# Retimed epilogue steps on the tensor engine and a new order of the scalar engine's per-item work in a three-layer graph network

A Trainium2 kernel in raw Bass, reviewed for correctness before it was run.

## The reference

~~~python
import numpy as np
import jax
import jax.numpy as jnp
def _softmax(x, axis=-1):
    return jax.nn.softmax(x, axis=axis)
def _gelu(x):
    return jax.nn.gelu(x, approximate=True)
def _silu(x):
    return jax.nn.silu(x)
def _sigmoid(x):
    return jax.nn.sigmoid(x)
def _layernorm(x, axis=-1, eps=1e-05):
    m = jnp.mean(x, axis=axis, keepdims=True)
    v = jnp.var(x, axis=axis, keepdims=True)
    return (x - m) / jnp.sqrt(v + eps)
def _scatter_add(tgt, idx, src, axis=0):
    return tgt.at[idx].add(src)
def _segment_sum(src, seg, n):
    return jax.ops.segment_sum(src, seg, n)
kernel_name = 'mk_adj_preln_d1_adj_r2_b7f4cd'
def setup_inputs(seed: int=0):
    np.random.seed(seed)
    _w = jnp.asarray
    def _rec_inputs():
        import jax
        import jax.numpy as jnp
        _gk = jax.random.key(seed)
        x = -0.0005207 + 1.001 * jax.random.normal(jax.random.fold_in(_gk, 1), (4096, 128), jnp.float32)
        _a = jax.random.bernoulli(jax.random.fold_in(_gk, 2), 0.00195312, (4096, 4096))
        _a = jnp.logical_or(_a, jnp.swapaxes(_a, -1, -2))
        _a = jnp.logical_or(_a, jnp.eye(4096, dtype=bool))
        _af = _a.astype(jnp.float32)
        adj = _af
        return (x, adj)
    x, adj = _rec_inputs()
    def _L0_gnn_setup():
        import jax, jax.numpy as jnp
        import numpy as np
        N = 4096
        EMB = 128
        EDGE_P = 0.004
        LN_EPS = 1e-05
        def _layernorm(h, g, b):
            mu = jnp.mean(h, axis=-1, keepdims=True)
            var = jnp.mean(jnp.square(h - mu), axis=-1, keepdims=True)
            return (h - mu) * jax.lax.rsqrt(var + LN_EPS) * g + b
        key = jax.random.key(seed)
        ks = jax.random.split(key, 10)
        x = jax.random.normal(ks[0], (N, EMB), dtype=jnp.float32)
        adj = (jax.random.uniform(ks[1], (N, N)) < EDGE_P).astype(jnp.float32)
        adj = jnp.fill_diagonal(adj, 1.0, inplace=False)
        s = 1.0 / np.sqrt(EMB)
        W1 = jax.random.normal(ks[2], (EMB, EMB), dtype=jnp.float32) * s
        b1 = jax.random.normal(ks[3], (EMB,), dtype=jnp.float32) * s
        W2 = jax.random.normal(ks[4], (EMB, EMB), dtype=jnp.float32) * s
        b2 = jax.random.normal(ks[5], (EMB,), dtype=jnp.float32) * s
        W3 = jax.random.normal(ks[6], (EMB, EMB), dtype=jnp.float32) * s
        b3 = jax.random.normal(ks[7], (EMB,), dtype=jnp.float32) * s
        ones = jnp.ones((EMB,), jnp.float32)
        zeros = jnp.zeros((EMB,), jnp.float32)
        return {'x': x, 'adj': adj, 'W1': W1, 'b1': b1, 'W2': W2, 'b2': b2, 'W3': W3, 'b3': b3, 'g1': ones, 'be1': zeros, 'g2': ones, 'be2': zeros, 'g3': ones, 'be3': zeros}
    _L0_gnn_all = _L0_gnn_setup()
    _L0_gnn_in = {k: v for k, v in _L0_gnn_all.items() if k in ('W1', 'b1', 'W2', 'b2', 'W3', 'b3', 'g1', 'be1', 'g2', 'be2', 'g3', 'be3')}
    del _L0_gnn_all
    return {'x': x, 'adj': adj, 'L0_gnn_W1': _L0_gnn_in['W1'], 'L0_gnn_b1': _L0_gnn_in['b1'], 'L0_gnn_W2': _L0_gnn_in['W2'], 'L0_gnn_b2': _L0_gnn_in['b2'], 'L0_gnn_W3': _L0_gnn_in['W3'], 'L0_gnn_b3': _L0_gnn_in['b3'], 'L0_gnn_g1': _L0_gnn_in['g1'], 'L0_gnn_be1': _L0_gnn_in['be1'], 'L0_gnn_g2': _L0_gnn_in['g2'], 'L0_gnn_be2': _L0_gnn_in['be2'], 'L0_gnn_g3': _L0_gnn_in['g3'], 'L0_gnn_be3': _L0_gnn_in['be3']}
def reference(x, adj, L0_gnn_W1, L0_gnn_b1, L0_gnn_W2, L0_gnn_b2, L0_gnn_W3, L0_gnn_b3, L0_gnn_g1, L0_gnn_be1, L0_gnn_g2, L0_gnn_be2, L0_gnn_g3, L0_gnn_be3):
    import jax
    import jax.numpy as jnp
    def _L0_gnn_ref(x, adj, W1, b1, W2, b2, W3, b3, g1, be1, g2, be2, g3, be3):
        import jax, jax.numpy as jnp
        import numpy as np
        N = 4096
        EMB = 128
        EDGE_P = 0.004
        LN_EPS = 1e-05
        def _layernorm(h, g, b):
            mu = jnp.mean(h, axis=-1, keepdims=True)
            var = jnp.mean(jnp.square(h - mu), axis=-1, keepdims=True)
            return (h - mu) * jax.lax.rsqrt(var + LN_EPS) * g + b
        dinv = jnp.sum(adj, axis=-1) ** (-0.5)
        A = adj * dinv[:, None] * dinv[None, :]
        h1 = x @ W1 + b1
        n1 = _layernorm(jax.nn.relu(A @ h1) + h1, g1, be1)
        h2 = n1 @ W2 + b2
        n2 = _layernorm(jax.nn.relu(A @ h2) + n1, g2, be2)
        h3 = n2 @ W3 + b3
        n3 = _layernorm(jax.nn.relu(A @ h3) + n2, g3, be3)
        return n3
    h = jnp.maximum(_layernorm(x, axis=-1), 0.0)
    x = x + _L0_gnn_ref(h, adj, L0_gnn_W1, L0_gnn_b1, L0_gnn_W2, L0_gnn_b2, L0_gnn_W3, L0_gnn_b3, L0_gnn_g1, L0_gnn_be1, L0_gnn_g2, L0_gnn_be2, L0_gnn_g3, L0_gnn_be3)
    return x
_drawn_inputs = setup_inputs
def setup_inputs(seed=0):
    import zlib
    import numpy as np
    out = dict(_drawn_inputs(seed))
    spreads = {'L0_gnn_g1': (1.0, 0.2),
     'L0_gnn_be1': (0.0, 0.1),
     'L0_gnn_g2': (1.0, 0.2),
     'L0_gnn_be2': (0.0, 0.1),
     'L0_gnn_g3': (1.0, 0.2),
     'L0_gnn_be3': (0.0, 0.1)}
    factors = {}
    for name, (base, spread) in spreads.items():
        noise = np.random.default_rng([zlib.crc32(name.encode()), seed]).standard_normal(out[name].shape)
        drawn = base * np.exp(spread * noise) if base else spread * noise
        out[name] = jnp.asarray(drawn.astype(out[name].dtype))
    for name, factor in factors.items():
        out[name] = (out[name] * factor).astype(out[name].dtype)
    return out
~~~

## The kernel before

This version passed the check below.

~~~python
from contextlib import ExitStack
import concourse.bass as bass
from concourse import mybir
FP32 = mybir.dt.float32
FP16 = mybir.dt.float16
FP8 = mybir.dt.float8e4
FP8W = mybir.dt.float8e5
I32 = mybir.dt.int32
ALU = mybir.AluOpType
ACT = mybir.ActivationFunctionType
AX = mybir.AxisListType
P = 128
N = 4096
E = 128
T = N // P
CW = 512
NC = N // CW
TC = CW // P
LAYERS = 3
EPS = 1e-5
HS_SCALE = 4096.0
UNIT = 2048
UPB = N // UNIT
UNITS = T * UPB
SLOTS = 4
NA = 6
PRO_BANK, SYM_BANK = 6, 7
XPARTS = 4
DIGITS = 8
GROUPS = []
_used = DIGITS + 1
for _k in range(T):
    _need = _k // TC + 1
    if _used + _need > DIGITS:
        GROUPS.append([])
        _used = 0
    GROUPS[-1].append((_k, _used))
    _used += _need
GROUP_ENDS = {g[-1][0]: n for n, g in enumerate(GROUPS)}
GROUP_STARTS = {g[0][0]: n for n, g in enumerate(GROUPS)}
FIRST_DIGIT = {k: d for g in GROUPS for k, d in g}
ITEMS = [(l, c, c * TC, TC) for l in range(LAYERS) for c in range(NC)]
_l, _c, _t, _n = ITEMS.pop()
ITEMS += [(_l, _c, _t, _n // 2), (_l, _c - 2, _t + _n // 2, _n // 2)]
LAST = 2 * NC
PACE, N_LAG, H_LAG = 12, 23, 26
WIDE = 4
FIRST_AT = [0] * NA + [(q - NA + 1) * T for q in range(NA, NC)]
FIRST_AT += [(NC - NA + max(WIDE, q - NC + 1)) * T for q in range(NC, LAST)]
FIRST_AT += [FIRST_AT[-1] + max(2, q - LAST + 1) * T for q in range(LAST, len(ITEMS))]
BACK_AT = []
for _q, _f in enumerate(FIRST_AT):
    BACK_AT.append(max(_f + 3, BACK_AT[-1] + (PACE if _q < LAST else 4) if BACK_AT else 0))
RUNS = [[0]]
for _q in range(1, LAST):
    if BACK_AT[_q] > BACK_AT[_q - 1] + H_LAG:
        RUNS.append([])
    RUNS[-1].append(_q)
EV_EXACT = 0
EV_SYM = EV_EXACT + UNITS
EV_LO = EV_SYM + len(GROUPS)
EV_END = EV_LO + LAYERS * T
_NORM = ["y", "stats", "moments", "variance", "rstd", "centred"]
_NEXT = ["n_transposed", "nT_copied", "projected", "h", "h_kept", "h_scaled", "hs_stored"]
_LAYER = ["row_transposed", "rowT_copied", "summed", "dinv_fetched", "residual_fetched", "scaled"]
STEPS = ([["dinv_fetched"] + _NORM + ["n"] + _NEXT]
         + [_LAYER + _NORM + ["gained", "n"] + _NEXT] * (LAYERS - 1)
         + [_LAYER + _NORM + ["gained", "n", "result"]])
def tile_begins(stage, i):
    return i * len(STEPS[stage]) + (1 + T * sum(len(STEPS[s]) for s in range(stage)))
def after(stage, i, step):
    return tile_begins(stage, i) + (STEPS[stage].index(step) + 1)
def general_sync(nc, sp, m):
    for stage in range(LAYERS + 1):
        with sp.Fori(0, T) as i:
            sp.wait_ge(m.step, tile_begins(stage, i))
            if stage:
                sp.dma_start(m.row[:, :], m.adj[bass.ts(i, P), :]).then_inc(m.row_in, 16)
            if stage in (0, LAYERS):
                sp.dma_start(m.xt[:, :], m.x[bass.ts(i, P), :]).then_inc(m.x_in, 16)
            if stage == LAYERS:
                sp.wait_ge(m.step, after(stage, i, "result"))
                sp.dma_start(m.out[bass.ts(i, P), :], m.result[:, :]).then_inc(m.stored, 16)
    sp.wait_ge(m.stored, 16 * T)
def general_tensor(nc, pe, m):
    for stage in range(LAYERS + 1):
        with pe.Fori(0, T) as i:
            if stage:
                pe.wait_ge(m.row_in, (i + (stage - 1) * T + 1) * 16)
                for k in range(T):
                    last = nc.tensor.transpose(m.bank[k // TC][:, (k % TC) * P:(k % TC + 1) * P],
                                               m.row[:, k * P:(k + 1) * P], m.ident[:, :])
                last.then_inc(m.step, 1)
                pe.wait_ge(m.step, after(stage, i, "rowT_copied"))
                for k in range(T):
                    last = nc.tensor.matmul(m.bank[0][:, 0:E], m.rowT[:, k, :], m.hs[(stage - 1) % 2][:, k, :],
                                            start=(k == 0), stop=(k == T - 1))
                last.then_inc(m.step, 1)
            if stage < LAYERS:
                pe.wait_ge(m.step, after(stage, i, "n"))
                nc.tensor.transpose(m.bank[1][:, 0:P], m.n[:, :], m.ident[:, :]).then_inc(m.step, 1)
                pe.wait_ge(m.step, after(stage, i, "nT_copied"))
                nc.tensor.matmul(m.bank[2][:, 0:E], m.nT[:, :], m.w[:, stage, :], start=True,
                                 stop=True).then_inc(m.step, 1)
def general_scalar(nc, act, m):
    for stage in range(LAYERS + 1):
        with act.Fori(0, T) as i:
            if stage:
                act.wait_ge(m.step, after(stage, i, "row_transposed"))
                for c in range(NC):
                    last = nc.scalar.activation(m.rowT[:, c * TC:(c + 1) * TC, :], m.tiles(m.bank[c][:, :]), ACT.Copy)
                last.then_inc(m.step, 1)
            if stage < LAYERS:
                act.wait_ge(m.step, after(stage, i, "n_transposed"))
                nc.scalar.activation(m.nT[:, :], m.bank[1][:, 0:P], ACT.Copy).then_inc(m.step, 1)
def general_pool(nc, pool, m):
    for stage in range(LAYERS + 1):
        with pool.Fori(0, T) as i:
            pool.wait_ge(m.step, after(stage, i, "moments"))
            nc.gpsimd.tensor_tensor(m.var[:, :], m.mv[:, 1:2], m.eps[:, :], ALU.add).then_inc(m.step, 1)
            pool.wait_ge(m.step, after(stage, i, "variance"))
            nc.gpsimd.tensor_tensor(m.rstd[:, :], m.var[:, :], m.mhalf[:, 0:1], ALU.pow).then_inc(m.step, 1)
def general_vector(nc, dve, m):
    def carry():
        nc.vector.memset(m.carrier[:, :], 0.0)
    nc.vector.memset(m.eps[:, :], EPS).then_inc(m.step, 1)
    for stage in range(LAYERS + 1):
        with dve.Fori(0, T) as i:
            def then(ins, step):
                ins.then_inc(m.step, 1)
                dve.wait_ge(m.step, after(stage, i, step))
            if stage:
                dve.wait_ge(m.step, after(stage, i, "summed"))
                carry()
                then(nc.vector.tensor_copy(m.dinv_i[:, :], m.dinv[:, bass.ds(i, 1)]), "dinv_fetched")
                carry()
                then(nc.vector.tensor_copy(m.res_i[:, :], m.res[:, bass.ds(i, 1), :]), "residual_fetched")
                then(nc.vector.tensor_scalar(m.y[:, :], m.bank[0][:, 0:E], m.dinv_i[:, :], 0.0, ALU.mult, ALU.max),
                     "scaled")
                then(nc.vector.tensor_tensor(m.y[:, :], m.y[:, :], m.res_i[:, :], ALU.add), "y")
            else:
                dve.wait_ge(m.x_in, (i + 1) * 16)
                dve.wait_ge(m.step, tile_begins(stage, i))
                carry()
                then(nc.vector.tensor_copy(m.dinv_i[:, :], m.dinv[:, bass.ds(i, 1)]), "dinv_fetched")
                then(nc.vector.tensor_copy(m.y[:, :], m.xt[:, :]), "y")
            then(nc.vector.bn_stats(m.st[:, :], m.y[:, :]), "stats")
            carry()
            then(nc.vector.bn_aggr(m.mv[:, :], m.st[:, :]), "moments")
            dve.wait_ge(m.step, after(stage, i, "rstd"))
            then(nc.vector.tensor_scalar(m.y[:, :], m.y[:, :], m.mv[:, 0:1], m.rstd[:, :], ALU.subtract, ALU.mult),
                 "centred")
            if stage:
                then(nc.vector.tensor_tensor(m.y[:, :], m.y[:, :], m.g[:, stage - 1, :], ALU.mult), "gained")
                then(nc.vector.tensor_tensor(m.n[:, :], m.y[:, :], m.be[:, stage - 1, :], ALU.add), "n")
            else:
                then(nc.vector.tensor_scalar(m.n[:, :], m.y[:, :], 0.0, None, ALU.max), "n")
            if stage < LAYERS:
                dve.wait_ge(m.step, after(stage, i, "projected"))
                then(nc.vector.tensor_tensor(m.h[:, :], m.bank[2][:, 0:E], m.b[:, stage, :], ALU.add), "h")
                kept = m.n if stage else m.h
                carry()
                then(nc.vector.tensor_copy(m.res[:, bass.ds(i, 1), :], kept[:, :]), "h_kept")
                then(nc.vector.tensor_scalar(m.h[:, :], m.h[:, :], m.dinv_i[:, :], None, ALU.mult), "h_scaled")
                carry()
                then(nc.vector.tensor_copy(m.hs[stage % 2][:, bass.ds(i, 1), :], m.h[:, :]), "hs_stored")
            else:
                dve.wait_ge(m.x_in, (i + T + 1) * 16)
                then(nc.vector.tensor_tensor(m.result[:, :], m.n[:, :], m.xt[:, :], ALU.add), "result")
def build(nc, x, adj, w, b, g, be, out):
    x_v = x.rearrange("(t p) e -> p t e", p=P)
    out_v = out.rearrange("(t p) e -> p t e", p=P)
    adj_v = adj.rearrange("(t p) n -> t p n", p=P)
    ctx = ExitStack()
    with ctx:
        def sb(name, shape, dt):
            return ctx.enter_context(nc.sbuf_tensor(name, shape, dt))
        def sem(name):
            return ctx.enter_context(nc.semaphore(name))
        adj8 = sb("adj8", [P, T, N], FP8)
        stage = sb("stage", [P, SLOTS * UNIT], FP32)
        nres = sb("nres", [P, T, E], FP32)
        hs_a = sb("hs_a", [P, T, 2, E], FP16)
        ident = sb("ident", [P, P], FP32)
        wplus = sb("wplus", [P, DIGITS, P], FP8W)
        wminus = sb("wminus", [P, DIGITS, P], FP8W)
        zeros = sb("zeros", [P, P], FP8W)
        w_sb = sb("w_sb", [P, LAYERS, E], FP32)
        b_bc = sb("b_bc", [P, LAYERS, E], FP32)
        g_bc = sb("g_bc", [P, LAYERS, E], FP32)
        be_bc = sb("be_bc", [P, LAYERS, E], FP32)
        junk = sb("junk", [P, 2, UNIT], FP8)
        evidence = sb("evidence", [P, EV_END], FP32)
        rs_part = sb("rs_part", [P, T, UPB], FP32)
        rowsum = sb("rowsum", [P, T], FP32)
        dinv = sb("dinv", [P, T], FP32)
        dinv_in = sb("dinv_in", [P, T], FP32)
        dinv_out = sb("dinv_out", [P, T], FP32)
        mhalf = sb("mhalf", [P, TC], FP32)
        ones = sb("ones", [P, 1], FP32)
        st0 = sb("st0", [P, TC, 6], FP32)
        mv0 = sb("mv0", [P, TC, 2], FP32)
        var0 = sb("var0", [P, TC], FP32)
        rstd0 = sb("rstd0", [P, T], FP32)
        st = sb("st", [P, TC, 6], FP32)
        mv = sb("mv", [P, 2, TC, 2], FP32)
        vare = sb("vare", [P, 2, TC], FP32)
        rstd = sb("rstd", [P, 2, TC], FP32)
        nmean = sb("nmean", [P, 2, TC], FP32)
        nmr = sb("nmr", [P, 2, TC], FP32)
        ev_sum = sb("ev_sum", [P, 1], FP32)
        clean = sb("clean", [1, 1], I32)
        x_sb = adj8[:, T - 4:T, :].rearrange("p a n -> p (a n)").bitcast(FP32).rearrange("p (t e) -> p t e", e=E)
        xT = adj8[:, T - 5:T - 4, :].rearrange("p a n -> p (a n)").bitcast(FP32).rearrange("p (s n) -> p s n", n=CW)
        hs_b = stage[:, 0:N].bitcast(FP16).rearrange("p (t h e) -> p t h e", h=2, e=E)
        xb = stage[:, 0:N].rearrange("p (t e) -> p t e", e=E)
        def epi(n):
            return stage[:, N + 2 * n * CW:N + 2 * (n + 1) * CW].rearrange("p (s n) -> p s n", n=CW)
        reluT, nT, yb, hb = epi(0), epi(1), epi(2), epi(3)
        hs_of = [hs_a, hs_b, hs_a]
        bank = [ctx.enter_context(nc.psum_tensor(f"bank{i}", [P, CW], FP32)) for i in range(NC)]
        def tiles(ap):
            return ap.rearrange("p (t e) -> p t e", e=E)
        x_in = [sem(f"x_in{i}") for i in range(XPARTS)]
        params_in = sem("params_in")
        x_again = sem("x_again")
        slot_in = [sem(f"slot_in{i}") for i in range(SLOTS)]
        ident_0 = sem("ident_0")
        ident_ok = sem("ident_ok")
        const_ok = sem("const_ok")
        converted = sem("converted")
        checked = sem("checked")
        pool_step = sem("pool_step")
        dinv_ok = sem("dinv_ok")
        dout_ok = sem("dout_ok")
        stat0 = sem("stat0")
        mv0_ok = sem("mv0_ok")
        rstd0_ok = sem("rstd0_ok")
        relu0_ok = sem("relu0_ok")
        xT_ps = sem("xT_ps")
        xT_ok = sem("xT_ok")
        h1_ps = sem("h1_ps")
        h1_ok = sem("h1_ok")
        hi1_ok = sem("hi1_ok")
        lo1_ok = sem("lo1_ok")
        sym_ps = sem("sym_ps")
        sym_read = sem("sym_read")
        acc_done = sem("acc_done")
        relu_ok = sem("relu_ok")
        back_ps = sem("back_ps")
        y_ok = sem("y_ok")
        stat_ok = sem("stat_ok")
        mv_ok = sem("mv_ok")
        rstd_ok = sem("rstd_ok")
        nmean_ok = sem("nmean_ok")
        z_ok = sem("z_ok")
        zg_ok = sem("zg_ok")
        n_ok = sem("n_ok")
        nT_ps = sem("nT_ps")
        nT_ok = sem("nT_ok")
        h_ps = sem("h_ps")
        h_ok = sem("h_ok")
        hi_ok = sem("hi_ok")
        lo_ok = sem("lo_ok")
        xb_ok = sem("xb_ok")
        ev_step = sem("ev_step")
        ev_ps = sem("ev_ps")
        clean_ok = sem("clean_ok")
        out_done = sem("out_done")
        class General:
            pass
        m = General()
        taken = [0]
        def room(cols):
            first = taken[0]
            taken[0] += cols
            return adj8[:, :, :].rearrange("p t n -> p (t n)").bitcast(FP32)[:, first:taken[0]]
        m.x, m.adj, m.out = x, adj, out
        m.row = room(N)
        m.rowT = room(N).rearrange("p (t n) -> p t n", n=P)
        m.hs = [room(N).rearrange("p (t n) -> p t n", n=E) for _ in range(2)]
        m.xt, m.y, m.res_i, m.n, m.nT, m.h, m.result = (room(E) for _ in range(7))
        m.dinv_i, m.var, m.rstd, m.eps, m.carrier = (room(1) for _ in range(5))
        m.st, m.mv = room(6), room(2)
        m.res, m.dinv, m.ident, m.mhalf = nres, dinv, ident, mhalf
        m.w, m.b, m.g, m.be, m.bank, m.tiles = w_sb, b_bc, g_bc, be_bc, bank, tiles
        m.step = sem("general_step")
        m.row_in = sem("general_row_in")
        m.x_in = sem("general_x_in")
        m.stored = sem("general_stored")
        def unless_clean(eng):
            eng.wait_ge(clean_ok, 1)
            verdict = eng.alloc_register()
            eng.reg_load(verdict, clean[0:1, 0:1])
            return eng.If_eq(verdict, 0)
        block = ctx.enter_context(nc.Block())
        @block.sync
        def _(sp):
            for u in range(UNITS):
                s = u % SLOTS
                if u >= SLOTS:
                    sp.wait_ge(converted, u - SLOTS + 1)
                    sp.wait_ge(checked, u - SLOTS + 1)
                c0 = (u % UPB) * UNIT
                sp.dma_start(stage[:, s * UNIT:(s + 1) * UNIT],
                             adj_v[u // UPB, :, c0:c0 + UNIT]).then_inc(slot_in[s], 16)
            sp.wait_ge(acc_done, 2 * NC)
            sp.dma_start(xb, x_v).then_inc(x_again, 16)
            for q in range(LAST, len(ITEMS)):
                _, _, t0, nt = ITEMS[q]
                sp.wait_ge(n_ok, q + 1)
                sp.dma_start(out_v[:, t0:t0 + nt, :], nres[:, t0:t0 + nt, :]).then_inc(out_done, 16)
            sp.wait_ge(out_done, 16 * (len(ITEMS) - LAST))
            with unless_clean(sp):
                general_sync(nc, sp, m)
        @block.gpsimd
        def _(pool):
            steps = [0]
            def chain(ins):
                steps[0] += 1
                ins.then_inc(pool_step, 1)
                pool.wait_ge(pool_step, steps[0])
            nc.gpsimd.memset(ident[:, :], 0.0).then_inc(ident_0, 1)
            nc.gpsimd.memset(mhalf[:, :], -0.5)
            nc.gpsimd.memset(ones[:, :], 1.0)
            pool.wait_ge(ident_0, 1)
            nc.gpsimd.affine_select(out=ident[:, :], in_=ident[:, :], compare_op=ALU.not_equal, fill=1.0,
                                    base=0, pattern=[[-1, P]], channel_multiplier=1).then_inc(ident_ok, 1)
            pool.wait_ge(ident_ok, 1)
            def rstd_of_x(i):
                pool.wait_ge(mv0_ok, i + 1)
                chain(nc.gpsimd.tensor_scalar(var0[:, :], mv0[:, :, 1], EPS, None, ALU.add))
                nc.gpsimd.tensor_tensor(rstd0[:, i * TC:(i + 1) * TC], var0[:, :], mhalf[:, :],
                                        ALU.pow).then_inc(rstd0_ok, 1)
            rstd_of_x(0)
            for k in range(T):
                if k % TC == 0 and k // TC + 1 < NC:
                    rstd_of_x(k // TC + 1)
                pool.wait_ge(converted, UPB * (k + 1))
                chain(nc.gpsimd.tensor_tensor(rowsum[:, k:k + 1], rs_part[:, k, 0:1], rs_part[:, k, 1:2], ALU.add))
                chain(nc.gpsimd.tensor_tensor(dinv[:, k:k + 1], rowsum[:, k:k + 1], mhalf[:, 0:1], ALU.pow))
                nc.gpsimd.tensor_scalar(dinv_in[:, k:k + 1], dinv[:, k:k + 1], HS_SCALE, None,
                                        ALU.mult).then_inc(dinv_ok, 1)
            nc.gpsimd.tensor_scalar(dinv_out[:, :], dinv[:, :], 1.0 / HS_SCALE, None, ALU.mult).then_inc(dout_ok, 1)
            def shift(q):
                l, _, t0, nt = ITEMS[q]
                pool.wait_ge(zg_ok, q + 1)
                nc.gpsimd.tensor_tensor(nres[:, t0:t0 + nt, :], tiles(yb[:, q % 2, :])[:, 0:nt, :],
                                        be_bc[:, l:l + 1, :].to_broadcast([P, nt, E]), ALU.add).then_inc(n_ok, 1)
            for q in range(len(ITEMS)):
                l, _, _, nt = ITEMS[q]
                if q == LAST:
                    pool.wait_ge(x_again, 16)
                    nc.gpsimd.tensor_tensor(xb, xb, be_bc[:, LAYERS - 1:LAYERS, :].to_broadcast([P, T, E]),
                                            ALU.add).then_inc(xb_ok, 1)
                pool.wait_ge(mv_ok, q + 1)
                if q >= 2:
                    pool.wait_ge(z_ok, q - 1)
                chain(nc.gpsimd.tensor_scalar(vare[:, q % 2, 0:nt], mv[:, q % 2, 0:nt, 1], EPS, None, ALU.add))
                last = nc.gpsimd.tensor_tensor(rstd[:, q % 2, 0:nt], vare[:, q % 2, 0:nt], mhalf[:, 0:nt], ALU.pow)
                if q < LAST:
                    chain(last)
                    pool.wait_ge(nmean_ok, q + 1)
                    last = nc.gpsimd.tensor_tensor(nmr[:, q % 2, :], nmean[:, q % 2, :], rstd[:, q % 2, :], ALU.mult)
                last.then_inc(rstd_ok, 1)
                if q < LAST:
                    shift(q)
            with unless_clean(pool):
                general_pool(nc, pool, m)
        @block.scalar
        def _(act):
            tx = T // XPARTS
            for i in range(XPARTS):
                act.dma_start(x_sb[:, i * tx:(i + 1) * tx, :], x_v[:, i * tx:(i + 1) * tx, :]).then_inc(x_in[i], 16)
                if i == 0:
                    for l in range(LAYERS):
                        act.dma_start(w_sb[:, l, :], w[l]).then_inc(params_in, 16)
                        act.dma_start(b_bc[:, l, :], b[l].partition_broadcast(P)).then_inc(params_in, 16)
                        act.dma_start(g_bc[:, l, :], g[l].partition_broadcast(P)).then_inc(params_in, 16)
                        act.dma_start(be_bc[:, l, :], be[l].partition_broadcast(P)).then_inc(params_in, 16)
            def convert(u):
                s, k, c0 = u % SLOTS, u // UPB, (u % UPB) * UNIT
                act.wait_ge(slot_in[s], 16 * (u // SLOTS + 1))
                if k == T - 5:
                    act.wait_ge(h1_ps, NC)
                if k == T - 4:
                    act.wait_ge(xT_ps, NC)
                nc.scalar.activation(adj8[:, k, c0:c0 + UNIT], stage[:, s * UNIT:(s + 1) * UNIT], ACT.Copy,
                                     accum_out=rs_part[:, k, u % UPB:u % UPB + 1],
                                     saturate=False).then_inc(converted, 1)
            def copy_xT(i):
                act.wait_ge(xT_ps, i + 1)
                if i >= 2:
                    act.wait_ge(h1_ps, i - 1)
                nc.scalar.activation(xT[:, i % 2, :], bank[PRO_BANK][:, :], ACT.Copy).then_inc(xT_ok, 1)
            def high_1(k):
                act.wait_ge(dinv_ok, k + 1)
                act.wait_ge(h1_ok, k // TC + 1)
                nc.scalar.activation(hs_a[:, k, 0, :], nres[:, k, :], ACT.Copy,
                                     scale=dinv_in[:, k:k + 1]).then_inc(hi1_ok, 1)
            def read_sym(n):
                act.wait_ge(sym_ps, n + 1)
                nc.scalar.activation(bank[SYM_BANK][:, :], bank[SYM_BANK][:, :], ACT.Abs,
                                     accum_out=evidence[:, EV_SYM + n:EV_SYM + n + 1]).then_inc(sym_read, 1)
            copy_xT(0)
            for k in range(T):
                convert(UPB * k)
                if k:
                    high_1(k - 1)
                convert(UPB * k + 1)
                if k % TC == 1 and k // TC + 1 < NC:
                    copy_xT(k // TC + 1)
                if k and k - 1 in GROUP_ENDS:
                    read_sym(GROUP_ENDS[k - 1])
            high_1(T - 1)
            read_sym(len(GROUPS) - 1)
            def relu_out(q):
                _, bk, _, nt = ITEMS[q]
                act.wait_ge(acc_done, q + 1)
                if q == 0:
                    act.wait_ge(checked, UNITS)
                if q >= 2:
                    act.wait_ge(back_ps, q - 1)
                nc.scalar.activation(reluT[:, q % 2, 0:nt * P], bank[bk][:, 0:nt * P], ACT.Relu).then_inc(relu_ok, 1)
            def standardise(q):
                act.wait_ge(rstd_ok, q + 1)
                y = tiles(yb[:, q % 2, :])
                for t in range(TC):
                    last = nc.scalar.activation(y[:, t, :], y[:, t, :], ACT.Identity, bias=nmr[:, q % 2, t:t + 1],
                                                scale=rstd[:, q % 2, t:t + 1])
                last.then_inc(z_ok, 1)
            def copy_nT(q):
                act.wait_ge(nT_ps, q + 1)
                if q >= 2:
                    act.wait_ge(h_ps, q - 1)
                nc.scalar.activation(nT[:, q % 2, :], bank[ITEMS[q][1]][:, :], ACT.Copy).then_inc(nT_ok, 1)
            def high(q):
                l, _, t0, nt = ITEMS[q]
                act.wait_ge(h_ok, q + 1)
                for t in range(nt):
                    k = t0 + t
                    last = nc.scalar.activation(hs_of[l + 1][:, k, 0, :], tiles(hb[:, q % 2, :])[:, t, :], ACT.Copy,
                                                scale=dinv_in[:, k:k + 1])
                last.then_inc(hi_ok, 1)
            for run in RUNS:
                ahead = 2 if run[0] == 0 else 1
                for q in run[:ahead]:
                    relu_out(q)
                for q in range(run[0], run[-1] + 3):
                    if q - 2 in run:
                        high(q - 2)
                    if q in run:
                        standardise(q)
                    if q + ahead in run:
                        relu_out(q + ahead)
                    if q - 1 in run:
                        copy_nT(q - 1)
            for q in range(LAST, len(ITEMS)):
                relu_out(q)
            with unless_clean(act):
                general_scalar(nc, act, m)
        @block.vector
        def _(dve):
            def check(u):
                s = u % SLOTS
                dve.wait_ge(slot_in[s], 16 * (u // SLOTS + 1))
                if u >= 2:
                    dve.wait_ge(checked, u - 1)
                src = stage[:, s * UNIT:(s + 1) * UNIT]
                nc.vector.scalar_tensor_tensor(out=junk[:, u % 2, :], in0=src, scalar=1.0, in1=src,
                                               op0=ALU.is_equal, op1=ALU.not_equal,
                                               accum_out=evidence[:, EV_EXACT + u:EV_EXACT + u + 1],
                                               saturate=False).then_inc(checked, 1)
            def norm_x(i):
                if i % (NC // XPARTS) == 0:
                    dve.wait_ge(x_in[i // (NC // XPARTS)], 16)
                for t in range(TC):
                    last = nc.vector.bn_stats(st0[:, t, :], x_sb[:, i * TC + t, :])
                last.then_inc(stat0, 1)
                dve.wait_ge(stat0, i + 1)
                if i:
                    dve.wait_ge(rstd0_ok, i)
                for t in range(TC):
                    last = nc.vector.bn_aggr(mv0[:, t, :], st0[:, t, :])
                last.then_inc(mv0_ok, 1)
                dve.wait_ge(mv0_ok, i + 1)
                for t in range(TC):
                    xt = x_sb[:, i * TC + t, :]
                    last = nc.vector.tensor_scalar(xt, xt, mv0[:, t, 0:1], 0.0, ALU.subtract, ALU.max)
                last.then_inc(relu0_ok, 1)
            def h_1(i):
                dve.wait_ge(h1_ps, i + 1)
                dve.wait_ge(rstd0_ok, i + 1)
                for t in range(TC):
                    k = i * TC + t
                    last = nc.vector.scalar_tensor_tensor(out=nres[:, k, :], in0=tiles(bank[PRO_BANK][:, :])[:, t, :],
                                                          scalar=rstd0[:, k:k + 1], in1=b_bc[:, 0, :],
                                                          op0=ALU.mult, op1=ALU.add)
                last.then_inc(h1_ok, 1)
            def low_1(k):
                dve.wait_ge(hi1_ok, k + 1)
                nc.vector.scalar_tensor_tensor(out=hs_a[:, k, 1, :], in0=nres[:, k, :], scalar=dinv_in[:, k:k + 1],
                                               in1=hs_a[:, k, 0, :], op0=ALU.mult, op1=ALU.subtract,
                                               accum_out=evidence[:, EV_LO + k:EV_LO + k + 1]).then_inc(lo1_ok, 1)
            dve.wait_ge(ident_ok, 1)
            nc.vector.memset(zeros[:, :], 0.0)
            for d in range(DIGITS):
                nc.vector.tensor_scalar(wplus[:, d, :], ident[:, :], float(4 ** d), None, ALU.mult, saturate=False)
                last = nc.vector.tensor_scalar(wminus[:, d, :], ident[:, :], -float(4 ** d), None, ALU.mult,
                                               saturate=False)
            last.then_inc(const_ok, 1)
            check(0)
            check(1)
            norm_x(0)
            for k in range(T):
                if k:
                    check(UPB * k)
                    low_1(k - 1)
                    check(UPB * k + 1)
                else:
                    dve.wait_ge(params_in, 16 * 4 * LAYERS)
                    h_1(0)
                if k % TC == 0 and k // TC + 1 < NC:
                    norm_x(k // TC + 1)
                if k % TC == 2 and k // TC + 1 < NC:
                    h_1(k // TC + 1)
            low_1(T - 1)
            dve.wait_ge(dout_ok, 1)
            def residual(q):
                l, bk, t0, nt = ITEMS[q]
                dve.wait_ge(back_ps, q + 1)
                if 2 <= q < LAST:
                    dve.wait_ge(n_ok, q - 1)
                y = tiles(yb[:, q % 2, :])
                for t in range(nt):
                    k = t0 + t
                    last = nc.vector.scalar_tensor_tensor(out=y[:, t, :], in0=tiles(bank[bk][:, :])[:, t, :],
                                                          scalar=dinv_out[:, k:k + 1], in1=nres[:, k, :],
                                                          op0=ALU.mult, op1=ALU.add)
                last.then_inc(y_ok, 1)
                dve.wait_ge(y_ok, q + 1)
                for t in range(nt):
                    last = nc.vector.bn_stats(st[:, t, :], y[:, t, :])
                last.then_inc(stat_ok, 1)
                dve.wait_ge(stat_ok, q + 1)
                if q >= 2:
                    dve.wait_ge(rstd_ok, q - 1)
                for t in range(nt):
                    last = nc.vector.bn_aggr(mv[:, q % 2, t, :], st[:, t, :])
                last.then_inc(mv_ok, 1)
                if q < LAST:
                    dve.wait_ge(mv_ok, q + 1)
                    nc.vector.tensor_scalar(nmean[:, q % 2, :], mv[:, q % 2, :, 0], -1.0, None,
                                            ALU.mult).then_inc(nmean_ok, 1)
            def gain(q):
                l, _, _, nt = ITEMS[q]
                y = tiles(yb[:, q % 2, :])[:, 0:nt, :]
                dve.wait_ge(z_ok, q + 1)
                nc.vector.tensor_tensor(y, y, g_bc[:, l:l + 1, :].to_broadcast([P, nt, E]), ALU.mult).then_inc(zg_ok, 1)
            def result(q):
                _, _, t0, nt = ITEMS[q]
                y = tiles(yb[:, q % 2, :])
                dve.wait_ge(rstd_ok, q + 1)
                for t in range(nt):
                    last = nc.vector.tensor_scalar(y[:, t, :], y[:, t, :], mv[:, q % 2, t, 0:1],
                                                   rstd[:, q % 2, t:t + 1], ALU.subtract, ALU.mult)
                last.then_inc(z_ok, 1)
                gain(q)
                dve.wait_ge(zg_ok, q + 1)
                dve.wait_ge(xb_ok, 1)
                nc.vector.tensor_tensor(nres[:, t0:t0 + nt, :], y[:, 0:nt, :], xb[:, t0:t0 + nt, :],
                                        ALU.add).then_inc(n_ok, 1)
            def bias(q):
                l, bk, _, nt = ITEMS[q]
                dve.wait_ge(h_ps, q + 1)
                nc.vector.tensor_tensor(tiles(hb[:, q % 2, :]), tiles(bank[bk][:, :]),
                                        b_bc[:, l + 1:l + 2, :].to_broadcast([P, nt, E]), ALU.add).then_inc(h_ok, 1)
            def low(q):
                l, _, t0, nt = ITEMS[q]
                hs = hs_of[l + 1]
                dve.wait_ge(h_ok, q + 1)
                dve.wait_ge(hi_ok, q + 1)
                for t in range(nt):
                    k = t0 + t
                    ev = EV_LO + (l + 1) * T + k
                    last = nc.vector.scalar_tensor_tensor(out=hs[:, k, 1, :], in0=tiles(hb[:, q % 2, :])[:, t, :],
                                                          scalar=dinv_in[:, k:k + 1], in1=hs[:, k, 0, :],
                                                          op0=ALU.mult, op1=ALU.subtract,
                                                          accum_out=evidence[:, ev:ev + 1])
                last.then_inc(lo_ok, 1)
            for run in RUNS:
                for q in range(run[0], run[-1] + 3):
                    if q in run:
                        residual(q)
                    if q - 2 in run:
                        bias(q - 2)
                    if q - 1 in run:
                        gain(q - 1)
                    if q - 2 in run:
                        low(q - 2)
            dve.wait_ge(lo_ok, LAST)
            dve.wait_ge(sym_read, len(GROUPS))
            nc.vector.tensor_scalar(evidence[:, EV_LO:EV_END], evidence[:, EV_LO:EV_END], 0.0, None,
                                    ALU.mult).then_inc(ev_step, 1)
            dve.wait_ge(ev_step, 1)
            nc.vector.tensor_reduce(ev_sum[:, :], evidence[:, :], AX.X, ALU.add).then_inc(ev_step, 1)
            for q in range(LAST, len(ITEMS)):
                residual(q)
                result(q)
                if q == LAST + 2:
                    dve.wait_ge(ev_ps, 1)
                    nc.vector.tensor_scalar(clean[:, :], bank[NC - 1][0:1, 0:1], 0.0, None,
                                            ALU.is_equal).then_inc(clean_ok, 1)
            with unless_clean(dve):
                dve.wait_ge(out_done, 16 * (len(ITEMS) - LAST))
                general_vector(nc, dve, m)
        @block.tensor
        def _(pe):
            def transpose_x(i):
                pe.wait_ge(relu0_ok, i + 1)
                if i:
                    pe.wait_ge(h1_ok, i)
                for t in range(TC):
                    last = nc.tensor.transpose(bank[PRO_BANK][:, t * P:(t + 1) * P], x_sb[:, i * TC + t, :], ident[:, :])
                last.then_inc(xT_ps, 1)
            def project_x(i):
                pe.wait_ge(xT_ok, i + 1)
                for t in range(TC):
                    last = nc.tensor.matmul(bank[PRO_BANK][:, t * E:(t + 1) * E], xT[:, i % 2, t * P:(t + 1) * P],
                                            w_sb[:, 0, :], start=True, stop=True)
                last.then_inc(h1_ps, 1)
            def symmetry(k):
                pe.wait_ge(converted, UPB * (k + 1))
                if k in GROUP_STARTS:
                    if GROUP_STARTS[k]:
                        pe.wait_ge(sym_read, GROUP_STARTS[k])
                    nc.tensor.matmul(bank[SYM_BANK][:, :], zeros[:, :], adj8[:, 0, 0:CW],
                                     start=True, stop=False)
                for j0 in range(0, k + 1, TC):
                    d = FIRST_DIGIT[k] + j0 // TC
                    j1 = min(j0 + TC, k + 1)
                    for j in range(j0, j1):
                        nc.tensor.matmul(bank[SYM_BANK][:, (j - j0) * P:(j - j0 + 1) * P],
                                         adj8[:, j, k * P:(k + 1) * P], wplus[:, d, :], start=False, stop=False)
                    last = nc.tensor.matmul(bank[SYM_BANK][:, 0:(j1 - j0) * P], wminus[:, d, :],
                                            adj8[:, k, j0 * P:j1 * P], start=False,
                                            stop=(k in GROUP_ENDS and j1 == k + 1))
                if k in GROUP_ENDS:
                    last.then_inc(sym_ps, 1)
            def accumulate(qs, k):
                hs = hs_of[ITEMS[qs[0]][0]]
                for part in range(2):
                    for q in qs:
                        _, bk, t0, nt = ITEMS[q]
                        last = nc.tensor.matmul(bank[bk][:, 0:nt * P], hs[:, k, part, :],
                                                adj8[:, k, t0 * P:(t0 + nt) * P],
                                                start=(k == 0 and part == 0), stop=(k == T - 1 and part == 1))
                        if k == T - 1 and part == 1:
                            last.then_inc(acc_done, 1)
            def back(q):
                _, bk, _, nt = ITEMS[q]
                pe.wait_ge(relu_ok, q + 1)
                for t in range(nt):
                    last = nc.tensor.transpose(bank[bk][:, t * P:(t + 1) * P], reluT[:, q % 2, t * P:(t + 1) * P],
                                               ident[:, :])
                last.then_inc(back_ps, 1)
            def transpose_n(q):
                _, bk, t0, nt = ITEMS[q]
                pe.wait_ge(n_ok, q + 1)
                for t in range(nt):
                    last = nc.tensor.transpose(bank[bk][:, t * P:(t + 1) * P], nres[:, t0 + t, :], ident[:, :])
                last.then_inc(nT_ps, 1)
            def project(q):
                l, bk, _, nt = ITEMS[q]
                pe.wait_ge(nT_ok, q + 1)
                for t in range(nt):
                    last = nc.tensor.matmul(bank[bk][:, t * E:(t + 1) * E], nT[:, q % 2, t * P:(t + 1) * P],
                                            w_sb[:, l + 1, :], start=True, stop=True)
                last.then_inc(h_ps, 1)
            pe.wait_ge(ident_ok, 1)
            transpose_x(0)
            pe.wait_ge(params_in, 16 * 4 * LAYERS)
            project_x(0)
            pe.wait_ge(const_ok, 1)
            for k in range(T):
                if k:
                    pe.wait_ge(lo1_ok, k)
                    accumulate(range(NA), k - 1)
                if k % TC == 1 and k // TC + 1 < NC:
                    transpose_x(k // TC + 1)
                symmetry(k)
                if k % TC == 1 and k // TC + 1 < NC:
                    project_x(k // TC + 1)
            pe.wait_ge(lo1_ok, T)
            accumulate(range(NA), T - 1)
            due = {}
            for q in range(len(ITEMS) - 1):
                due.setdefault(BACK_AT[q], []).append((back, q))
                if q < LAST:
                    due.setdefault(BACK_AT[q] + N_LAG, []).append((transpose_n, q))
                    due.setdefault(BACK_AT[q] + H_LAG, []).append((project, q))
            g = 0
            def products(qs, k):
                nonlocal g
                accumulate(qs, k)
                for _ in qs:
                    g += 1
                    for step, q in due.pop(g, ()):
                        step(q)
            for q in range(NA, NC):
                if q == PRO_BANK:
                    pe.wait_ge(h1_ok, NC)
                if q == SYM_BANK:
                    pe.wait_ge(sym_read, len(GROUPS))
                for k in range(T):
                    products([q], k)
            for e in range(NC):
                pe.wait_ge(lo_ok, e + 1)
                for k in range(e * TC, (e + 1) * TC):
                    if e:
                        products(list(range(NC, NC + min(e, WIDE))), k)
                if e < WIDE:
                    for k in range((e + 1) * TC):
                        products([NC + e], k)
            for q in range(NC + WIDE, LAST):
                for k in range(T):
                    products([q], k)
            for k in range(T):
                if k % TC == 0:
                    pe.wait_ge(lo_ok, NC + k // TC + 1)
                products([LAST, LAST + 1], k)
            for q in range(LAST + 2, len(ITEMS)):
                if q == LAST + 3:
                    pe.wait_ge(ev_step, 2)
                    nc.tensor.matmul(bank[NC - 1][0:1, 0:1], ev_sum[:, :], ones[:, :], start=True,
                                     stop=True).then_inc(ev_ps, 1)
                if ITEMS[q][1] == NC - 1:
                    pe.wait_ge(clean_ok, 1)
                if q == len(ITEMS) - 1:
                    pe.wait_ge(y_ok, q - 2)
                for k in range(T):
                    products([q], k)
            assert not due, due
            back(len(ITEMS) - 1)
            with unless_clean(pe):
                general_tensor(nc, pe, m)
_PARAMS = ["W", "b", "g", "be"]
def kernel(**inputs):
    import numpy as _np
    import concourse.bacc as _bacc
    from concourse import mybir as _mybir
    from concourse.bass_utils import run_bass_kernel_spmd as _run
    nc = _bacc.Bacc("TRN2", target_bir_lowering=False, num_devices=1)
    arrays, aps = {}, {}
    for name in ["x", "adj"] + [f"L0_gnn_{p}{l + 1}" for p in _PARAMS for l in range(LAYERS)]:
        a = _np.ascontiguousarray(inputs[name])
        arrays[f"in_{name}"] = a
        aps[name] = nc.dram_tensor(f"in_{name}", a.shape, _mybir.dt.from_np(a.dtype), kind="ExternalInput").ap()
    out = nc.dram_tensor("out_0", (N, E), _mybir.dt.float32, kind="ExternalOutput").ap()
    w, b, g, be = ([aps[f"L0_gnn_{p}{l + 1}"] for l in range(LAYERS)] for p in _PARAMS)
    build(nc, aps["x"], aps["adj"], w, b, g, be, out)
    r = _run(nc, [arrays], core_ids=[0])
    return r.results[0]["out_0"]
~~~

## The change

The change spaces the per-item epilogue steps (transpose back, transpose of the normalised rows, projection) further apart among the tensor engine's products, so that the other engines have time to finish before their results are needed. When an item would start after its predecessor's second transpose, it is moved past that predecessor's projection and opens a new run. On the scalar engine, the Relu evacuation of a coming item goes first in its trip if that item's products are due by then. Otherwise it goes last, after the copy that the projection waits for.

~~~diff
--- before.py
+++ after.py
@@ -42,16 +42,19 @@
 ITEMS = [(l, c, c * TC, TC) for l in range(LAYERS) for c in range(NC)]
 _l, _c, _t, _n = ITEMS.pop()
 ITEMS += [(_l, _c, _t, _n // 2), (_l, _c - 2, _t + _n // 2, _n // 2)]
 LAST = 2 * NC
-PACE, N_LAG, H_LAG = 12, 23, 26
+PACE, N_LAG, H_LAG = 14, 23, 28
 WIDE = 4
 FIRST_AT = [0] * NA + [(q - NA + 1) * T for q in range(NA, NC)]
 FIRST_AT += [(NC - NA + max(WIDE, q - NC + 1)) * T for q in range(NC, LAST)]
 FIRST_AT += [FIRST_AT[-1] + max(2, q - LAST + 1) * T for q in range(LAST, len(ITEMS))]
 BACK_AT = []
 for _q, _f in enumerate(FIRST_AT):
-    BACK_AT.append(max(_f + 3, BACK_AT[-1] + (PACE if _q < LAST else 4) if BACK_AT else 0))
+    _at = max(_f + 3, BACK_AT[-1] + (PACE if _q < LAST else 4) if BACK_AT else 0)
+    if 0 < _q < LAST and BACK_AT[-1] + N_LAG <= _at:
+        _at = max(_at, BACK_AT[-1] + H_LAG + 1)
+    BACK_AT.append(_at)
 RUNS = [[0]]
 for _q in range(1, LAST):
     if BACK_AT[_q] > BACK_AT[_q - 1] + H_LAG:
         RUNS.append([])
@@ -446,16 +449,19 @@
                 ahead = 2 if run[0] == 0 else 1
                 for q in run[:ahead]:
                     relu_out(q)
                 for q in range(run[0], run[-1] + 3):
+                    early = q in run and q + ahead in run and FIRST_AT[q + ahead] <= BACK_AT[q]
+                    if early:
+                        relu_out(q + ahead)
                     if q - 2 in run:
                         high(q - 2)
                     if q in run:
                         standardise(q)
-                    if q + ahead in run:
-                        relu_out(q + ahead)
                     if q - 1 in run:
                         copy_nT(q - 1)
+                    if q + ahead in run and not early:
+                        relu_out(q + ahead)
             for q in range(LAST, len(ITEMS)):
                 relu_out(q)
             with unless_clean(act):
                 general_scalar(nc, act, m)
~~~

## The check

The check is the build for the chip, then a run in the instruction-level simulator with its race detector on. The run must end, and the outputs must be finite and agree with the reference within bounds. The ways it can end:

A. it passes
B. a data race: two accesses to the same memory (SBUF, PSUM or DRAM) that nothing orders, a PSUM bank conflict among them
C. a semaphore race: a wait that different increments can meet, or an increment or clear that is not ordered with a wait and can change what the wait sees
D. deadlock or hang: instructions wait on each other for ever, whether the build finds the cycle, the simulator stops, or the run times out
E. NaN or inf turns up in an output or on the way
F. wrong values: finite, but they differ from the reference by more than the check allows
G. a read of memory that was never written or still holds another tile's data, or an access out of bounds
H. the build refuses the kernel: no space, an operand or instruction that the hardware rules do not allow, or a check of the builder such as low-precision accumulation
I. the chip stops the program with an error

## The review, before the run

The arithmetic, buffers and semaphores are unchanged. Only the tensor engine's step positions and the scalar engine's order move, so a deadlock is the first risk and an ordering that had been implied by the old positions is the second.

**Schedule worked out.** The products finish at `FIRST_AT` = 0 for items 0–5, then 32, 64, 192 ×4, 224, 256, 288, 320. `BACK_AT` becomes 3, 17, 31, 45, 59, 73, 87, 101 for items 0–7. Items 8–13 get 195, 209, 223, 237, 251, 265.

Item 14 would be 291. Since 265+23 ≤ 291, it is raised to 294. Item 15 is 323, equal to 294+29. `RUNS` is [0..7], [8..13], [14], [15].

**Run boundaries.** The scalar engine finishes `high(last)`, which needs that item's projection, before the next run's `relu_out`. The projections of items 7, 13 and 14 are at 129, 293 and 322. The next backs are at 195, 294 and 323, so each projection comes first. The margins of one product at 293/294 and 322/323 are enough, because program order on the tensor engine decides.

**Same-position steps.** `project(q-2)` and `back(q)` share a position, for example 31. `due` is filled in order of q, so the projection goes first. It needs `copy_nT(q-2)`, which the scalar engine issues in trip q-1.

**Early Relu.**
- In run 0, `relu_out(q+2)` waits `back_ps` ≥ q+1, which is `back(q)`. That back needs `relu_out(q)` (two trips earlier or the prefill) and `copy_nT(q-2)`, both already issued.
- Items 2–7 are all early; items 6 and 7 finish at 32 and 64, before 59 and 73.
- In run 1, items 9–12 are early and wait only for `back(q-1)`. Item 12 needs position 224, and `back(10)` at 223 is already unblocked.

**Late Relu.** Only item 13 is late, since 256 > 251. The order is then `copy_nT(11)` after the transpose at 260, `relu_out(13)`, and `project(11)` followed by `back(13)` at 265. No cycle. Every item gets exactly one `relu_out`, in increasing q, so the `relu_ok` counts hold.

**DVE order.** `residual(q)` precedes `gain(q-1)`, so `back(q)` must come before `transpose_n(q-1)`. The spacing is 14 against 23 inside each run.

**`lo_ok` waits.**
- Layer 1 needs 1..8 after positions 64, 68, 80, 100, 128, 144, 160, 176. Projections 0..7 are at 31, 45, 59, 73, 87, 101, 115, 129. `low(q)` also follows `residual(q+2)`, whose backs at 31, 45, 59, 73, 87, 101 are early enough.
- Layer 2 needs 9..16 after 320, 328, …, 376. The last projections are at 322 (needed by 368) and 351 (needed by 376).

**Buffers.**
- `reluT` reuse: `act.wait_ge(back_ps, q - 1)`.
- `nT` reuse: `act.wait_ge(h_ps, q - 1)`.
- `yb` reuse: `dve.wait_ge(n_ok, q - 1)`. Items 16 and 17 skip that wait, but transposes 14 and 15 (317, 346) waited for `n_ok` before backs 387 and 391.
- `mv` waits for `rstd_ok`, and `rstd`/`nmr` wait for `z_ok`.
- `hb`: `low(q-2)` waits `hi_ok` and precedes `bias(q)` on DVE.

**PSUM banks.**
- Items 8–11 start at 65, 73, 89, 113 behind `lo_ok` 1–4, so the earlier `bias` reads are over.
- Item 17 starts on bank 1 under `lo_ok` ≥ 9 only. `transpose_n(13)` at 288 already waited, through Pool, for `gain(13)`, which follows `bias(9)` on DVE.
- Bank 5 for item 24 keeps its `y_ok` wait, and bank 7 keeps `clean_ok`.

**Tail.** The x reload over `hs_b` waits `acc_done` ≥ 16. All `due` entries (at most 579) fall before 608, so `assert not due` holds. Numerics, shapes and dtypes are untouched.

The least trusted place is the transition 13→14→15, with its one-product margins and the single late Relu beside it. The numbers close it.

Chances: A 94%, B 2%, C 0.5%, D 2%, E 0.3%, F 0.5%, G 0.3%, H 0.3%, I 0.1%.

Forecast: A

## The result

The version passed the check.

## An earlier try

An earlier version of this change deadlocked:

~~~text
DeadlockException: Deadlock detected!
simulate(): machine quiescent with 49 timeline(s) still parked — deadlock:
  core 0 I-1387: parked on SemWait { wait: SyncWait { sync_type: semaphore, id: 144, ant_name: Some("h_ok"), wait_mode: sem_ge_imm, wait_value: Some(13), wait_reg: None }, receive_overhead_ns: 8 }
  core 0 I-1388: parked on DeviceAcquire { device: Engine { engine: Activation, component: WAIT_STAGE }, role: OTHER, parts: DeviceParts { mask: 65535, mode: 0 } }
  core 0 I-1389: parked on DeviceAcquire { device: Engine { engine: Activation, component: WAIT_STAGE }, role: OTHER, parts: DeviceParts { mask: 65535, mode: 0 } }
  core 0 I-1390: parked on DeviceAcquire { device: Engine { engine: Activation, component: WAIT_STAGE }, role: OTHER, parts: DeviceParts { mask: 65535, mode: 0 } }
  core 0 I-1392: parked on DeviceAcquire { device: Engine { engine: Activation, component: WAIT_STAGE }, role: OTHER, parts: DeviceParts { mask: 65535, mode: 0 } }
  core 0 I-1393: parked on DeviceAcquire { device: Engine { engine: Activation, component: WAIT_STAGE }, role: OTHER, parts: DeviceParts { mask: 65535, mode: 0 } }
[cut]
~~~

From that version to this one:

~~~diff
--- before.py
+++ after.py
@@ -50,7 +50,10 @@
 FIRST_AT += [FIRST_AT[-1] + max(2, q - LAST + 1) * T for q in range(LAST, len(ITEMS))]
 BACK_AT = []
 for _q, _f in enumerate(FIRST_AT):
-    BACK_AT.append(max(_f + 3, BACK_AT[-1] + (PACE if _q < LAST else 4) if BACK_AT else 0))
+    _at = max(_f + 3, BACK_AT[-1] + (PACE if _q < LAST else 4) if BACK_AT else 0)
+    if 0 < _q < LAST and BACK_AT[-1] + N_LAG <= _at:
+        _at = max(_at, BACK_AT[-1] + H_LAG + 1)
+    BACK_AT.append(_at)
 RUNS = [[0]]
 for _q in range(1, LAST):
     if BACK_AT[_q] > BACK_AT[_q - 1] + H_LAG:
~~~

## Which parts matter

Each of these was run through the same check:

- the change without its part at lines 46 to 46 (from `PACE, N_LAG, H_LAG = 12, 23, 26`) of the kernel before: passed the check
- the change without its part at lines 53 to 53 (from `BACK_AT.append(max(_f + 3, BACK_AT[-1] + (PACE if _q < LAST else 4) if`) of the kernel before: deadlocked ("DeadlockException: Deadlock detected! / simulate(): machine quiescent with 49 timeline(s) still parked — deadlock: /   core 0 I-1387: parked on SemWait { wait: SyncWait { sync_type: semaphore, id: 144, ant_name: Some("h_ok"), wait_mode: sem_ge_imm, wait_value: Some(13), wait_reg: None }, receive_overhead_ns: 8 }")

## Why

**The rule that decides it.** A trip on the vector engine runs `residual(q)`, then `bias(q - 2)`, `gain(q - 1)` and `low(q - 2)`. `residual(q)` begins with `dve.wait_ge(back_ps, q + 1)`, so inside one run `back(q)` must precede `transpose_n(q-1)` on the tensor engine. The gap in `BACK_AT` must therefore be below `N_LAG` = 23, or above `H_LAG` so that `RUNS` is split. A gap from 23 to `H_LAG` inside a run closes a cycle. Exactly 23 is bad too, because `due` is filled in order of q and the earlier item's step goes first.

**The earlier try.** Without the clamp, items 8–13 sit at 195, 209, 223, 237, 251 and 265, and item 14 at max(291, 279) = 291. Since 291 is not above 265 + 28 = 293, item 14 stays in the run [8..14] with a gap of 26.

In code order, the tensor engine has `transpose_n(13)` at 288, `back(14)` at 291 and `project(13)` at 293. In trip 14 the vector engine has `residual(14)`, `bias(12)`, `gain(13)` and `low(12)`.

- `transpose_n(13)` waits for `n_ok` ≥ 14, which Pool's `shift(13)` gives after `zg_ok` 14, from `gain(13)`.
- `gain(13)` stands behind `residual(14)`, which waits for `back_ps` ≥ 15.
- That increment comes from `back(14)`, which stands behind `transpose_n(13)`.

The scalar engine is a bystander. Its trip 14 begins with `high(12)`, which waits for `h_ok` ≥ 13 from `bias(12)`, also behind `residual(14)`. The printed line waits on `h_ok` for 13 and is followed by parked lines on Activation, which fits. The printed list is cut and does not show the tensor, vector or Pool waits. Those come from the code.

**What repairs it.** The test `BACK_AT[-1] + N_LAG <= _at` is true for item 14, since 288 ≤ 291, and `_at` becomes 265 + 29 = 294. That is above 293, so item 14 gets its own run. Item 15 is at 323, above 294 + 28 = 322, and also stands alone. The vector engine then runs `gain(13)`, `bias(13)` and `low(13)` before `residual(14)`, and the tensor engine reaches `project(13)` at 293, before `back(14)` at 294.

The run without this part deadlocked with the same `h_ok` wait as the earlier try.

**Why the old numbers were safe.** With `12, 23, 26`, item 13 is at 259 and item 14 at 291. The gap of 32 exceeds 26, so the run already split there. The run that kept the old numbers with the rest of the change passed. In it the clamp moves nothing: item 14, for instance, is max(291, 286) = 291.

**A slip that would restore the cycle.** Dropping the `+ 1` gives 293, which is not above 293. Item 14 would rejoin the run, with `transpose_n(13)` at 288 still before `back(14)` (not run).

**Scalar engine order.** Each item in a run still gets one `relu_out`, in increasing q. An early one waits for products that end by `BACK_AT[q]` and for `back(q-1)` in run [8..13], or `back(q)` in run [0..7]. The scalar work those backs need was issued in earlier trips or before the loop. Only item 13 is late, since 256 > 251.

**Buffers.** In the runs, reuse of three buffers still stands on waits: `act.wait_ge(back_ps, q - 1)` for `reluT`, `act.wait_ge(h_ps, q - 1)` for `nT`, and `dve.wait_ge(n_ok, q - 1)` for `yb` below `LAST`. Items 16 and 17 skip the `yb` wait, but `transpose_n(14)` and `transpose_n(15)` at 317 and 346, which wait for `n_ok`, stand before the backs at 387 and 391. The race detector reported nothing.

**Not settled.** No run leaves out the scalar reordering alone, so whether the check needs it is not shown. No times are shown, so any gain in speed is open.

## On a chip

The code orders this schedule by semaphore counts, so slower or faster engines on a chip should not bring the cycle back, but no chip run is shown. PSUM bank sharing deserves the first look there: the Trainium skill's "PSUM — Partial Sum Buffer" page says two engines on one bank and quadrant at the same time raise an error instead of stalling. Whether the new spacing saves time on a chip rests on nothing shown.

## The review in hindsight

The forecast was right. The deciding step was "`residual(q)` precedes `gain(q-1)`, so `back(q)` must come before `transpose_n(q-1)`. The spacing is 14 against 23 inside each run." This is the condition that the earlier try broke at item 14.

The review also worked out the exact numbers on which the repair turns, "Since 265+23 ≤ 291, it is raised to 294", and named the transition 13→14→15 as the least trusted place. The run without the clamp fails at that transition.

One step was left undrawn. The review treated the one-product margins as a matter of `project` coming before the next back. It did not say that 291 would have left item 14 in the run [8..14], with `transpose_n(13)` at 288 ahead of `back(14)`. Setting `BACK_AT[_q] > BACK_AT[_q - 1] + H_LAG` beside the spacing rule shows that any gap from 23 to 28 is forbidden, and that the clamp exists to leave that band.

## What to carry to other kernels

When a change retimes steps that several in-order engines share, list the gaps that each engine's program order allows and test every gap between neighbours, especially where a lower bound such as `_f + 3` overrides the regular pace. Changing a threshold that decides how work is grouped, or the spacing compared with it, can move an item into another group and close a cycle: here, without the clamp, `PACE` at 14 cut the gap before item 14 from 32 to 26, which is above neither the old `H_LAG` of 26 nor the new one of 28. The first wait in a deadlock report may belong to a bystander: follow it back through each engine's code order until the chain returns to itself.
